# Five-stage pipelined transformer block with softmax key-value projections, causal attention, feed-forward

A Trainium2 kernel in raw Bass, and a series of changes to it. Each change is traced through the code, then its result is given.

Each step of the pipeline works on up to five sequences, one in each of the stages `qkv`, `attn`, `proj`, `mix` and `ffn`, where stage k handles sequence s - k. Every engine runs its own `step` list: the tensor engine does transposes and products into PSUM banks, the scalar engine exponentials and copies, the vector engine statistics, maxima and residuals, the Pool engine reciprocal roots, scaling and additions, and the sync engine moves data. A `Track` is one semaphore per engine and stage that rises by exactly 32 per sequence, so `at` turns a named event of a sequence into a count, and `back` names an earlier sequence. Some tiles exist twice and are chosen by `parity` or, inside a stage, by an index such as `j % 2`; most others that are rewritten are single and rely on a wait for their last reader. The small writes to `pool_gate` and `dve_gate` stand between a wait and the work that follows it.

## The inputs

The reference program's inputs, by name, type and shape:

~~~text
L0_attn_x: float32 [16, 256, 128]
L0_attn_qK: float32 [128, 128]
L0_attn_qV: float32 [128, 128]
L0_attn_kK: float32 [128, 128]
L0_attn_kV: float32 [128, 128]
L0_attn_vK: float32 [128, 128]
L0_attn_vV: float32 [128, 128]
L0_attn_pK: float32 [128, 128]
L0_attn_pV: float32 [128, 128]
L0_attn_fK: float32 [512, 128]
L0_attn_fV: float32 [512, 128]
L0_ffn_W1: float32 [512, 128]
L0_ffn_b1: float32 [512]
L0_ffn_W2: float32 [128, 512]
L0_ffn_b2: float32 [128]
~~~

## The kernel

This version passes the check below. Parts that the changes do not touch are left out, as marked.

~~~python
from contextlib import ExitStack
import concourse.bass as bass
from concourse import mybir
F32 = mybir.dt.float32
F32R = mybir.dt.float32r
BF16 = mybir.dt.bfloat16
ALU = mybir.AluOpType
ACT = mybir.ActivationFunctionType
AX = mybir.AxisListType
P = 128
EPS = 1e-5
MASKED = -1e30
TICKS = 32
class Sequence:
    def __init__(self, number, parity):
        self.number, self.parity = number, parity
    def has_before(self, n):
        return not isinstance(self.number, int) or self.number >= n
    def dmas(self, each, back=0):
        return self.number * (16 * each) + 16 * each * (1 - back)
    def dmas_of_parity(self, back=0):
        return (self.number - self.parity) * 8 + 16 * (1 - back // 2)
class Track:
    def __init__(self, sem, names):
        assert len(names) <= TICKS and len(set(names)) == len(names)
        self.sem, self.names = sem, list(names)
    def done(self, name):
        last = name == self.names[-1]
        return self.sem, TICKS - len(self.names) + 1 if last else 1
    def at(self, seq, name, back=0):
        k = self.names.index(name)
        rise = TICKS if k == len(self.names) - 1 else k + 1
        return self.sem, seq.number * TICKS + (rise - back * TICKS)
def build_block(nc, x, qK, qV, kK, kV, vK, vV, pK, pV, fK, fV, W1, b1, W2, b2, out):
    B, T, C = x.shape
    NP = qK.shape[0]
    NF = fK.shape[0]
    FF = W1.shape[0]
    H = 16
    D = C // H
    NT = T // P
    G = 4
    FC, KC = FF // P, NF // P
    ROWS = 3 * G * D
    SCALE = float(C) ** -0.5
    STAGES = 5
    assert (C, NP, NT, H, D, FC, KC) == (P, P, 2, 16, 8, 4, 4)
    with ExitStack() as ctx:
        def sb(name, shape, dt=F32):
            return ctx.enter_context(nc.sbuf_tensor(name, shape, dt))
        def bank(name):
            return ctx.enter_context(nc.psum_tensor(name, [P, 512], F32))
        def sem(name):
            return ctx.enter_context(nc.semaphore(name))
        def track(name, names):
            return Track(sem(name), names)
        ident = sb("ident", [P, P])
        ident_bf = sb("ident_bf", [P, P], BF16)
        ones = sb("ones", [P, P])
        row_mask = sb("row_mask", [P, G, P], BF16)
        col_mask = sb("col_mask", [P, G, P], BF16)
        block_sel3 = sb("block_sel3", [ROWS, 3, G])
        block_sel = sb("block_sel", [ROWS, G])
        pool_gate = sb("pool_gate", [P, 16])
        dve_gate = sb("dve_gate", [P, 1])
        power = sb("power", [P, 4])
        Kraw = sb("Kraw", [P, 3, C])
        KT_hi = sb("KT_hi", [C, 3 * NP], F32R)
        KT_lo = sb("KT_lo", [C, 3 * NP], F32R)
        Vraw = sb("Vraw", [P, 2, C])
        qkV = sb("qkV", [NP, 2, C])
        vV_sb = sb("vV_sb", [NP, C])
        pK_raw = sb("pK_raw", [NP, C])
# ... lines 74 to 209 left out
        STACKS = 6
        CONSTS = 19
        def dram_rows(a, seq):
            flat = a.rearrange("b t c -> (b t) c")
            return flat[bass.ds(seq.number * T, T), :].rearrange("(t p) c -> p t c", p=P)
        def run_steps(eng, step, after_first=None):
            def at(s, number):
                return [Sequence(number - k, (s - k) % 2) if not isinstance(number, int) or 0 <= s - k < B
                        else None for k in range(STAGES)]
# ... lines 219 to 228 left out
        def in_order(pieces):
            for piece, seq, *more in pieces:
                if seq is not None:
                    piece(seq, *more)
# ... lines 233 to 240 left out
            def load_x(seq):
                if seq.has_before(2):
                    sp.wait_ge(*dve_qkv.at(seq, "x1_1", back=2))
                sp.dma_start(x_in[seq.parity][:], dram_rows(x, seq)).then_inc(x_loaded[seq.parity], 16)
# ... lines 245 to 255 left out
            def move_max(seq):
                sp.wait_ge(*act_attn.at(seq, "max_T"))
                sp.dma_start(q_block[seq.parity][ROWS:ROWS + 1].bitcast(F32), nmaxT[:].bitcast(F32))\
                  .then_inc(max_moved, 16)
            def reload_x(seq):
                if seq.has_before(1):
                    sp.wait_ge(*pool_mix.at(seq, "x2", back=1))
                sp.dma_start(x_again[:], dram_rows(x, seq)).then_inc(x_reloaded, 16)
            def store(seq):
                sp.wait_ge(*pool_ffn.at(seq, "out"))
                sp.dma_start(dram_rows(out, seq), x_out[seq.parity][:]).then_inc(stored[seq.parity], 16)
            def step(qkv, attn, proj, mix, ffn):
                in_order([(load_x, qkv), (reload_x, mix), (move_max, attn), (stack, qkv), (store, ffn)])
# ... lines 269 to 272 left out
        def _(pool):
            for dst, src in ((pK_raw[:], pK), (pV_sb[:], pV),
# ... lines 275 to 279 left out
                             (b2_row[:], b2.rearrange("(a c) -> a c", a=1))):
                nc.gpsimd.dma_start(dst, src).then_inc(late_loads, 16)
            nc.gpsimd.memset(ident[:], 0.0).then_inc(consts, 1)
            nc.gpsimd.memset(ident_bf[:], 0.0).then_inc(consts, 1)
            nc.gpsimd.memset(power[:], -0.5).then_inc(consts, 1)
            nc.gpsimd.memset(row_mask[:], 0.0).then_inc(consts, 1)
            nc.gpsimd.memset(col_mask[:], 0.0).then_inc(consts, 1)
            nc.gpsimd.memset(block_sel3[:], 1.0).then_inc(consts, 1)
            nc.gpsimd.memset(ones[:], 1.0).then_inc(consts, 1)
            pool.wait_ge(consts, 7)
            nc.gpsimd.affine_select(out=ident[:], in_=ident[:], compare_op=ALU.not_equal, fill=1.0, base=0,
                                    pattern=[[-1, P]], channel_multiplier=1).then_inc(consts, 1)
            nc.gpsimd.affine_select(out=ident_bf[:], in_=ident_bf[:], compare_op=ALU.not_equal, fill=1.0,
                                    base=0, pattern=[[-1, P]], channel_multiplier=1).then_inc(consts, 1)
            nc.gpsimd.affine_select(out=row_mask[:], in_=row_mask[:], compare_op=ALU.is_ge, fill=MASKED,
                                    base=0, pattern=[[0, G], [-1, P]], channel_multiplier=1).then_inc(consts, 1)
            nc.gpsimd.affine_select(out=col_mask[:], in_=col_mask[:], compare_op=ALU.is_ge, fill=MASKED,
                                    base=0, pattern=[[0, G], [1, P]], channel_multiplier=-1).then_inc(consts, 1)
            nc.gpsimd.affine_select(out=block_sel3[:], in_=block_sel3[:], compare_op=ALU.is_ge, fill=0.0,
                                    base=0, pattern=[[-G * D, 3], [-D, G]], channel_multiplier=1)\
                .then_inc(consts, 1)
            pool.wait_ge(consts, 12)
            nc.gpsimd.affine_select(out=block_sel3[:], in_=block_sel3[:], compare_op=ALU.is_ge, fill=0.0,
                                    base=D - 1, pattern=[[G * D, 3], [D, G]], channel_multiplier=-1)\
                .then_inc(consts, 1)
            for i in range(2):
                nc.gpsimd.memset(v_head[i][:], 0.0).then_inc(consts, 1)
            pool.wait_ge(consts, 15)
            for i in range(2):
                nc.gpsimd.memset(k_stack[i][ROWS:ROWS + 1, :, :].bitcast(F32), 1.0).then_inc(consts, 1)
            pool.wait_ge(consts, 17)
            for i in range(2):
                nc.gpsimd.memset(v_head[i][:, :, :, D:D + 1], 1.0).then_inc(consts, 1)
            gates = iter(range(1000))
            def gate():
                n = next(gates) % pool_gate.shape[1]
                nc.gpsimd.tensor_tensor(pool_gate[:, n:n + 1], power[:, 0:1], power[:, 0:1], ALU.mult)
            def qkv_rstd(seq):
                pool.wait_ge(*dve_qkv.at(seq, "mv1"))
                if seq.has_before(1):
                    pool.wait_ge(*dve_qkv.at(seq, "ln1", back=1))
                gate()
                mv = q_mv[seq.parity]
                nc.gpsimd.tensor_scalar(q_var[:, 0, :], mv[:, :, 1], 1.0, EPS, ALU.mult, ALU.add)\
                    .then_inc(*pool_qkv.done("var"))
                nc.gpsimd.tensor_scalar(q_var[:, 1, :], mv[:, :, 1], 1.0 + EPS, EPS * EPS, ALU.mult, ALU.add)\
                    .then_inc(*pool_qkv.done("var2"))
                pool.wait_ge(*pool_qkv.at(seq, "var2"))
                if seq.has_before(2):
                    pool.wait_ge(*dve_qkv.at(seq, "x1_1", back=2))
                nc.gpsimd.tensor_tensor(q_rstd[seq.parity][:].rearrange("p a b -> p (a b)"),
                                        q_var[:].rearrange("p a b -> p (a b)"), power[:, 0:4], ALU.pow)\
                    .then_inc(*pool_qkv.done("rstd"))
            def qk_probs(seq, t):
                pool.wait_ge(*dve_qkv.at(seq, f"rsum{t}"))
                if seq.has_before(1):
                    pool.wait_ge(*pe_qkv.at(seq, "qk_prob_T", back=1))
                gate()
                for i, which in enumerate("qk"):
                    nc.gpsimd.tensor_scalar(q_prob[:, t, i, :], q_exp[:, t, i, :], q_rsum[:, t, i:i + 1], 1.0,
                                            ALU.mult, ALU.mult).then_inc(*pool_qkv.done(f"{which}{t}"))
            def q_blocks(seq):
                pool.wait_ge(stacked, seq.dmas(STACKS))
                if seq.has_before(2):
                    pool.wait_ge(*pe_attn.at(seq, "pv3", back=2))
                gate()
                for j in range(G):
                    nc.gpsimd.tensor_scalar(q_block[seq.parity][0:ROWS, G * j:G * j + G, :],
                                            q_stack[:].bitcast(F32), block_sel[:, j:j + 1], 1.0,
                                            ALU.mult, ALU.mult).then_inc(*pool_qkv.done(f"block{j}"))
            def rstd(seq, stage, var_of, names, mv, var, out_, readers):
                pool.wait_ge(*var_of)
                if readers:
                    pool.wait_ge(*readers)
                gate()
                nc.gpsimd.tensor_scalar(var[:], mv[:, :, 1], 1.0, EPS, ALU.mult, ALU.add)\
# ... lines 356 to 358 left out
            def proj_rstd(seq):
                rstd(seq, pool_proj, dve_proj.at(seq, "mv1"), ("var", "rstd"), p_mv, p_var, p_rstd, None)
            def mix_rstd(seq):
                rstd(seq, pool_mix, dve_mix.at(seq, "mv1"), ("var", "rstd"), m_mv, m_var, m_rstd, None)
            def add_x2(seq):
                pool.wait_ge(*dve_mix.at(seq, "ln1"))
                pool.wait_ge(x_reloaded, seq.dmas(1))
                if seq.has_before(2):
                    pool.wait_ge(*pool_ffn.at(seq, "out", back=2))
                nc.gpsimd.tensor_tensor(x2[seq.parity][:], y2_ln[:], x_again[:], ALU.add)\
                    .then_inc(*pool_mix.done("x2"))
            def z_rstd_(seq):
                rstd(seq, pool_mix, dve_mix.at(seq, "zmv1"), ("zvar", "zrstd"), z_mv, z_var, z_rstd, None)
            def ffn_rstd(seq):
                rstd(seq, pool_ffn, dve_ffn.at(seq, "mv1"), ("var", "rstd"), u_mv, u_var, u_rstd, None)
            def add_out(seq):
                pool.wait_ge(*dve_ffn.at(seq, "ln1"))
                if seq.has_before(2):
                    pool.wait_ge(stored[seq.parity], seq.dmas_of_parity(back=2))
                nc.gpsimd.tensor_tensor(x_out[seq.parity][:], u_ln[:], x2[seq.parity][:], ALU.add)\
                    .then_inc(*pool_ffn.done("out"))
            def step(qkv, attn, proj, mix, ffn):
                in_order([(qkv_rstd, qkv), (qk_probs, qkv, 0), (qk_probs, qkv, 1), (mix_rstd, mix), (add_x2, mix),
                          (z_rstd_, mix), (ffn_rstd, ffn), (add_out, ffn), (q_blocks, qkv), (proj_rstd, proj)])
            run_steps(pool, step)
        @block.scalar
        def _(act):
            def copy(dst, src, scale=1.0):
                return nc.scalar.activation(dst, src, ACT.Copy, scale=scale)
# ... lines 388 to 392 left out
                act.wait_ge(pe_prep, 3)
                copy(pKT[:], pf_bank[:, 0:NP], scale=SCALE).then_inc(act_prep, 1)
                act.wait_ge(dve_prep, 7)
                act.wait_ge(pe_prep, 5)
                copy(W1T[:], mix_bank[:]).then_inc(act_prep, 1)
                act.wait_ge(pe_prep, 6)
                copy(W2T[:].rearrange("p a c -> p (a c)"), pv_bank[:]).then_inc(act_prep, 1)
            def qkv_lnT(seq):
                act.wait_ge(*pe_qkv.at(seq, "ln_T"))
                if seq.has_before(1):
                    act.wait_ge(*pe_qkv.at(seq, "logits1", back=1))
                copy(hT_hi[:], qkv_bank[:, 0:T]).then_inc(*act_qkv.done("lnT_hi"))
            def qkv_exp(seq, t):
                act.wait_ge(*dve_qkv.at(seq, f"max{t}"))
                if seq.has_before(1):
                    act.wait_ge(*pool_qkv.at(seq, f"k{t}", back=1))
                    act.wait_ge(*pe_qkv.at(seq, "v_prob_T", back=1))
                for i, which in enumerate("qkv"):
                    nc.scalar.activation(q_exp[:, t, i, :], qkv_bank[:, i * NP:(i + 1) * NP], ACT.Exp,
                                         bias=q_nmax[:, t, i:i + 1], accum_out=q_sum[:, t, i:i + 1])\
                      .then_inc(*act_qkv.done(f"exp{t}{which}"))
            def qk_prob_T(seq):
                act.wait_ge(*pe_qkv.at(seq, "qk_prob_T"))
                copy(qkT_prob[:].rearrange("p a b -> p (a b)"), qkv_bank[:]).then_inc(*act_qkv.done("qk_prob_T"))
            def qk_high(seq):
                act.wait_ge(*pe_qkv.at(seq, "qk"))
                if seq.has_before(1):
                    act.wait_ge(stacked, seq.dmas(STACKS, back=1))
                copy(qk_hi[:].rearrange("p a b -> p (a b)"), qkv_bank[:]).then_inc(*act_qkv.done("qk_hi"))
            def attn_max_T(seq):
                act.wait_ge(*pe_attn.at(seq, "max_T"))
                if seq.has_before(1):
                    act.wait_ge(max_moved, seq.dmas(1, back=1))
                copy(nmaxT[:], pv_bank[0:H, 0:T]).then_inc(*act_attn.done("max_T"))
            def attn_exp(seq, i):
                act.wait_ge(*pe_attn.at(seq, f"col{i}"))
                j, kind = divmod(i, 3)
                if j >= 2:
                    act.wait_ge(*pe_attn.at(seq, f"pv{j - 2}"))
                elif seq.has_before(1):
                    act.wait_ge(*pe_attn.at(seq, f"pv{j + 2}", back=1))
                src = col_bank[i % 2]
                if kind < 2:
                    dst = probs0[j % 2][:, 2 * kind:2 * kind + 2, :].rearrange("p a b -> p (a b)")
                else:
                    dst = probs1[j % 2][:].rearrange("p a b -> p (a b)")
                nc.scalar.activation(dst, src[:], ACT.Exp).then_inc(*act_attn.done(f"exp{i}"))
            def attn_out(seq, half):
                act.wait_ge(*pe_attn.at(seq, f"pv{2 * half + 1}"))
                if seq.has_before(2):
                    act.wait_ge(*pe_proj.at(seq, "att_T1", back=2))
                copy(oT_raw[seq.parity][:, 2 * half:2 * half + 2, :].rearrange("p a b -> p (a b)"), pv_bank[:])\
                    .then_inc(*act_attn.done(f"out{half}"))
            def proj_o_T(seq):
                act.wait_ge(*pe_proj.at(seq, "o_T"))
                if seq.has_before(1):
                    act.wait_ge(*pe_proj.at(seq, "logits", back=1))
                copy(oT[:], pf_bank[:, 0:T]).then_inc(*act_proj.done("o_T"))
            def proj_exp(seq):
                act.wait_ge(*dve_proj.at(seq, "max"))
                if seq.has_before(1):
                    act.wait_ge(*pe_proj.at(seq, "prob_T", back=1))
                for t in range(NT):
                    nc.scalar.activation(p_exp[:, t, :], pf_bank[:, t * NP:(t + 1) * NP], ACT.Exp,
                                         bias=p_nmax[:, t:t + 1], accum_out=p_sum[:, t:t + 1])\
                      .then_inc(*act_proj.done(f"exp{t}"))
            def mix_lnT(seq):
                act.wait_ge(*pe_mix.at(seq, "ln_T"))
                if seq.has_before(1):
                    act.wait_ge(*pe_mix.at(seq, "logits1", back=1))
                copy(fT_hi[:], mix_bank[:, 0:T]).then_inc(*act_mix.done("lnT_hi"))
            def mix_exp(seq, t):
                act.wait_ge(*dve_mix.at(seq, f"max{t}"))
                if seq.has_before(1):
                    act.wait_ge(*pe_mix.at(seq, f"prob_T{t}", back=1))
                nc.scalar.activation(m_exp[:, t, :], mix_bank[:], ACT.Exp, bias=m_nmax[:, t:t + 1],
                                     accum_out=m_sum[:, t:t + 1]).then_inc(*act_mix.done(f"exp{t}"))
            def mix_prob_T(seq, t):
                act.wait_ge(*pe_mix.at(seq, f"prob_T{t}"))
                if seq.has_before(1):
                    act.wait_ge(*pe_mix.at(seq, "out", back=1))
                copy(mT_exp[:, t].rearrange("p a b -> p (a b)"), mix_bank[:]).then_inc(*act_mix.done(f"prob_T{t}"))
            def ffn_zT(seq):
                act.wait_ge(*pe_ffn.at(seq, "z_T"))
                if seq.has_before(1):
                    act.wait_ge(*pe_ffn.at(seq, "up1", back=1))
                copy(zT_hi[:], pf_bank[:, 0:T]).then_inc(*act_ffn.done("zT_hi"))
            def ffn_relu(seq, half):
                act.wait_ge(*pe_ffn.at(seq, f"up{half}"))
                if seq.has_before(1):
                    act.wait_ge(*pe_ffn.at(seq, "down", back=1))
                for i in range(2):
                    a = 2 * half + i
                    nc.scalar.activation(hidden[:, a, :], pf_bank[:, i * T:(i + 1) * T], ACT.Relu,
                                         bias=b1_sb[:, a:a + 1]).then_inc(*act_ffn.done(f"relu{a}"))
            def step(qkv, attn, proj, mix, ffn):
                in_order([
                    (mix_lnT, mix), (mix_exp, mix, 0), (qkv_lnT, qkv), (mix_exp, mix, 1), (ffn_zT, ffn),
                    (qkv_exp, qkv, 0), (mix_prob_T, mix, 0), (proj_o_T, proj), (qkv_exp, qkv, 1),
                    (mix_prob_T, mix, 1), (ffn_relu, ffn, 0), (proj_exp, proj), (qk_prob_T, qkv),
                    (attn_max_T, attn), (qk_high, qkv),
                    (attn_exp, attn, 0),
                    (ffn_relu, ffn, 1), (attn_exp, attn, 1), (attn_exp, attn, 2), (attn_exp, attn, 3),
                    (attn_exp, attn, 4), (attn_exp, attn, 5), (attn_exp, attn, 6), (attn_exp, attn, 7),
                    (attn_exp, attn, 8), (attn_out, attn, 0), (attn_exp, attn, 9), (attn_exp, attn, 10),
                    (attn_exp, attn, 11), (attn_out, attn, 1)])
            run_steps(act, step, prep_rest)
        @block.vector
        def _(dve):
            def flat(ap):
                return ap.rearrange("p a b -> p (a b)")
            dve.wait_ge(first_loads, 16 * 6)
            for i, scale in enumerate((float(D) ** -0.5, 1.0)):
                nc.vector.tensor_scalar(qkV[:, i, :].rearrange("p (j d g) -> p j d g", j=G, d=D, g=G),
                                        Vraw[:, i, :].rearrange("p (j g d) -> p j d g", j=G, d=D, g=G),
                                        scale, None, ALU.mult).then_inc(dve_prep, 1)
            dve.wait_ge(consts, CONSTS)
            nc.vector.tensor_reduce(block_sel[:], block_sel3[:].rearrange("p a b -> p b a"), axis=AX.X,
                                    op=ALU.add).then_inc(dve_prep, 1)
            dve.wait_ge(act_prep, 1)
            nc.vector.scalar_tensor_tensor(KT_lo[:], qkv_bank[:, 0:3 * NP], SCALE, KT_hi[:].bitcast(F32),
                                           ALU.mult, ALU.subtract).then_inc(dve_prep, 1)
            def prep_rest():
                dve.wait_ge(late_loads, 16 * 8)
# ... lines 517 to 521 left out
                nc.vector.scalar_tensor_tensor(fKT_lo[:], mix_bank[:], SCALE, fKT_hi[:].bitcast(F32),
                                               ALU.mult, ALU.subtract).then_inc(dve_prep, 1)
                dve.wait_ge(act_prep, 3)
                dve.wait_ge(pe_prep, 4)
                nc.vector.tensor_scalar(W_thr[:], pf_bank[:, 0:2], 0.5 / (FF * C), 0.5 * EPS, ALU.mult, ALU.add)\
                  .then_inc(dve_prep, 1)
                dve.wait_ge(dve_prep, 8)
                nc.vector.tensor_scalar(W_nthr[:], W_thr[:], -1.0, None, ALU.mult).then_inc(dve_prep, 1)
                nc.vector.tensor_copy(b1_sb[:], pf_bank[:, 2 * P:2 * P + FC]).then_inc(dve_prep, 1)
                for t in range(NT):
# ... lines 532 to 538 left out
                dve.wait_ge(dve_prep, 14)
                nc.vector.tensor_scalar(W_neg[:], W2_raw[:], W_nthr[:, 1:2], None, ALU.is_lt)\
                  .then_inc(dve_prep, 1)
                dve.wait_ge(dve_prep, 15)
                nc.vector.scalar_tensor_tensor(W2_q[:], W2_raw[:], W_thr[:, 1:2], W_neg[:],
                                               ALU.is_gt, ALU.subtract).then_inc(dve_prep, 1)
            def norm_stats(seq, src, stats, mv, stage, prefix=""):
                for t in range(NT):
                    nc.vector.bn_stats(stats[:, t, :], src[:, t, :]).then_inc(*stage.done(f"{prefix}stats{t}"))
                dve.wait_ge(*stage.at(seq, f"{prefix}stats{NT - 1}"))
                nc.vector.memset(dve_gate[:], 0.0)
                for t in range(NT):
                    nc.vector.bn_aggr(mv[:, t, :], stats[:, t, :]).then_inc(*stage.done(f"{prefix}mv{t}"))
            def normalise(dst, src, mv, rstd, t):
                return nc.vector.tensor_scalar(dst, src, mv[:, t, 0:1], rstd[:, t:t + 1], ALU.subtract, ALU.mult)
            def qkv_stats(seq):
                dve.wait_ge(x_loaded[seq.parity], seq.dmas_of_parity())
                norm_stats(seq, x_in[seq.parity], q_stats, q_mv[seq.parity], dve_qkv)
            def qkv_ln(seq):
                dve.wait_ge(*pool_qkv.at(seq, "rstd"))
                if seq.has_before(1):
                    dve.wait_ge(*pe_qkv.at(seq, "ln_T", back=1))
                for t in range(NT):
                    normalise(h_ln[:, t, :], x_in[seq.parity][:, t, :], q_mv[seq.parity],
                              q_rstd[seq.parity][:, 1, :], t).then_inc(*dve_qkv.done(f"ln{t}"))
            def qkv_lnT(seq):
                dve.wait_ge(*act_qkv.at(seq, "lnT_hi"))
                if seq.has_before(1):
                    dve.wait_ge(*pe_qkv.at(seq, "logits1", back=1))
                nc.vector.tensor_tensor(hT_lo[:], qkv_bank[:, 0:T], hT_hi[:].bitcast(F32), ALU.subtract)\
                  .then_inc(*dve_qkv.done("lnT_lo"))
            def qkv_max(seq, t):
                dve.wait_ge(*pe_qkv.at(seq, f"logits{t}"))
                nc.vector.tensor_reduce(q_nmax[:, t, :], qkv_bank[:, 0:3 * NP].rearrange("p (a b) -> p a b", a=3),
                                        axis=AX.X, op=ALU.max, negate=True).then_inc(*dve_qkv.done(f"max{t}"))
            def qkv_rsum(seq, t):
                dve.wait_ge(*act_qkv.at(seq, f"exp{t}v"))
                nc.vector.reciprocal(q_rsum[:, t, :], q_sum[:, t, :]).then_inc(*dve_qkv.done(f"rsum{t}"))
            def qk_low(seq):
                dve.wait_ge(*act_qkv.at(seq, "qk_hi"))
                nc.vector.tensor_tensor(flat(qk_lo[:]), qkv_bank[:], flat(qk_hi[:]).bitcast(F32), ALU.subtract)\
                  .then_inc(*dve_qkv.done("qk_lo"))
            def v_prob_T(seq):
                dve.wait_ge(*pe_qkv.at(seq, "v_prob_T"))
                nc.vector.tensor_copy(vT_prob[:], qkv_bank[:, 0:T]).then_inc(*dve_qkv.done("v_prob_T"))
            def v_out(seq):
                dve.wait_ge(*pe_qkv.at(seq, "v"))
                if seq.has_before(2):
                    dve.wait_ge(*pe_attn.at(seq, "pv3", back=2))
                for t in range(NT):
                    nc.vector.tensor_scalar(v_head[seq.parity][:, t, :, 0:D],
                                            qkv_bank[:, t * P:(t + 1) * P].rearrange("p (h d) -> p h d", d=D),
                                            q_rsum[:, t, 2:3], None, ALU.mult).then_inc(*dve_qkv.done(f"v{t}"))
            def keep_x1(seq):
                for t in range(NT):
                    normalise(x1[seq.parity][:, t, :], x_in[seq.parity][:, t, :], q_mv[seq.parity],
                              q_rstd[seq.parity][:, 0, :], t).then_inc(*dve_qkv.done(f"x1_{t}"))
            def attn_max(seq, i):
                dve.wait_ge(*pe_attn.at(seq, f"row{i}"))
                if i == 0 and seq.has_before(1):
                    dve.wait_ge(*pe_attn.at(seq, "max_T", back=1))
                j, kind = divmod(i, 3)
                src = row_bank[i % 2]
                if kind < 2:
                    h = G * j + 2 * kind
                    nc.vector.tensor_reduce(a_nmax[:, 1, h:h + 2], src[:].rearrange("p (a b) -> p a b", a=2),
                                            axis=AX.X, op=ALU.max, negate=True).then_inc(*dve_attn.done(f"max{i}"))
                else:
                    nc.vector.tensor_reduce(a_nmax[:, 0, G * j:G * j + G], src[:].rearrange("p (a b) -> p a b", a=G),
                                            axis=AX.X, op=ALU.max, negate=True).then_inc(*dve_attn.done(f"max{i}"))
            def proj_o(seq, t):
                dve.wait_ge(*pe_proj.at(seq, f"att_T{t}"))
                if seq.has_before(1):
                    dve.wait_ge(*pe_proj.at(seq, "o_T", back=1))
                heads = pf_bank[:].rearrange("p (h r) -> p h r", r=32)
                nc.vector.reciprocal(o_rsum[:, t, :], heads[:, :, D]).then_inc(*dve_proj.done(f"rsum{t}"))
                dve.wait_ge(*dve_proj.at(seq, f"rsum{t}"))
                nc.vector.tensor_tensor(o_ln[:, t, :].rearrange("p (h d) -> p h d", d=D), heads[:, :, 0:D],
                                        o_rsum[:, t, :].unsqueeze(2).broadcast_to([P, H, D]), ALU.mult)\
                  .then_inc(*dve_proj.done(f"o{t}"))
            def proj_max(seq):
                dve.wait_ge(*pe_proj.at(seq, "logits"))
                nc.vector.tensor_reduce(p_nmax[:], pf_bank[:, 0:T].rearrange("p (a b) -> p a b", a=NT),
                                        axis=AX.X, op=ALU.max, negate=True).then_inc(*dve_proj.done("max"))
            def proj_prob_T(seq):
                dve.wait_ge(*pe_proj.at(seq, "prob_T"))
                nc.vector.tensor_copy(pT_exp[:], pf_bank[:, 0:T]).then_inc(*dve_proj.done("prob_T"))
            def residual(seq, stage, src, rsum, sums, add, dst):
                nc.vector.reciprocal(rsum[:], sums[:]).then_inc(*stage.done("rsum"))
                dve.wait_ge(*stage.at(seq, "rsum"))
                for t in range(NT):
                    nc.vector.scalar_tensor_tensor(dst[:, t, :], src[:, t * P:(t + 1) * P], rsum[:, t:t + 1],
                                                   add[:, t, :], ALU.mult, ALU.add).then_inc(*stage.done(f"y{t}"))
            def proj_y1(seq):
                dve.wait_ge(*pe_proj.at(seq, "out"))
                dve.wait_ge(*dve_qkv.at(seq, "x1_1"))
                residual(seq, dve_proj, pf_bank, p_rsum, p_sum, x1[seq.parity], y1[seq.parity])
                dve.wait_ge(*dve_proj.at(seq, "y1"))
                norm_stats(seq, y1[seq.parity], p_stats, p_mv, dve_proj)
            def proj_ln(seq):
# ... lines 639 to 641 left out
                for t in range(NT):
                    normalise(f_ln[:, t, :], y1[seq.parity][:, t, :], p_mv, p_rstd, t)\
                        .then_inc(*dve_proj.done(f"ln{t}"))
            def mix_lnT(seq):
                dve.wait_ge(*act_mix.at(seq, "lnT_hi"))
                nc.vector.tensor_tensor(fT_lo[:], mix_bank[:, 0:T], fT_hi[:].bitcast(F32), ALU.subtract)\
                  .then_inc(*dve_mix.done("lnT_lo"))
            def mix_max(seq, t):
                dve.wait_ge(*pe_mix.at(seq, f"logits{t}"))
                nc.vector.tensor_reduce(m_nmax[:, t:t + 1], mix_bank[:], axis=AX.X, op=ALU.max, negate=True)\
                  .then_inc(*dve_mix.done(f"max{t}"))
            def mix_y2(seq):
                dve.wait_ge(*pe_mix.at(seq, "out"))
                residual(seq, dve_mix, mix_bank, m_rsum, m_sum, y1[seq.parity], y2)
                dve.wait_ge(*dve_mix.at(seq, "y1"))
                norm_stats(seq, y2, m_stats, m_mv, dve_mix)
            def mix_ln(seq):
                dve.wait_ge(*pool_mix.at(seq, "rstd"))
                if seq.has_before(1):
                    dve.wait_ge(*pool_mix.at(seq, "x2", back=1))
                for t in range(NT):
                    normalise(y2_ln[:, t, :], y2[:, t, :], m_mv, m_rstd, t).then_inc(*dve_mix.done(f"ln{t}"))
            def z_stats_(seq):
                dve.wait_ge(*pool_mix.at(seq, "x2"))
                norm_stats(seq, x2[seq.parity], z_stats, z_mv, dve_mix, "z")
# ... lines 667 to 673 left out
            def ffn_zT(seq):
                dve.wait_ge(*act_ffn.at(seq, "zT_hi"))
                nc.vector.tensor_tensor(zT_lo[:], pf_bank[:, 0:T], zT_hi[:].bitcast(F32), ALU.subtract)\
                  .then_inc(*dve_ffn.done("zT_lo"))
            def ffn_u(seq):
                dve.wait_ge(*pe_ffn.at(seq, "down"))
                nc.vector.tensor_tensor(flat(u[:]), pf_bank[:, 0:NT * C], flat(b2_all[:]), ALU.add)\
                  .then_inc(*dve_ffn.done("u"))
                dve.wait_ge(*dve_ffn.at(seq, "u"))
                norm_stats(seq, u, u_stats, u_mv, dve_ffn)
            def ffn_ln(seq):
                dve.wait_ge(*pool_ffn.at(seq, "rstd"))
                if seq.has_before(1):
                    dve.wait_ge(*pool_ffn.at(seq, "out", back=1))
                for t in range(NT):
                    normalise(u_ln[:, t, :], u[:, t, :], u_mv, u_rstd, t).then_inc(*dve_ffn.done(f"ln{t}"))
            def step(qkv, attn, proj, mix, ffn):
                in_order([
                    (qkv_stats, qkv), (attn_max, attn, 0), (mix_lnT, mix), (attn_max, attn, 1),
                    (proj_o, proj, 0), (qkv_ln, qkv), (attn_max, attn, 2), (mix_max, mix, 0),
                    (proj_o, proj, 1), (attn_max, attn, 3), (qkv_lnT, qkv), (attn_max, attn, 4), (mix_max, mix, 1),
                    (attn_max, attn, 5), (ffn_zT, ffn), (qkv_max, qkv, 0), (attn_max, attn, 6), (attn_max, attn, 7),
                    (qkv_max, qkv, 1), (qkv_rsum, qkv, 0), (attn_max, attn, 8), (attn_max, attn, 9),
                    (proj_max, proj), (qkv_rsum, qkv, 1), (attn_max, attn, 10), (attn_max, attn, 11),
                    (mix_y2, mix), (mix_ln, mix), (qk_low, qkv), (z_stats_, mix), (proj_prob_T, proj),
                    (v_prob_T, qkv), (z_norm, mix), (v_out, qkv), (ffn_u, ffn), (proj_y1, proj), (ffn_ln, ffn),
                    (keep_x1, qkv), (proj_ln, proj)])
            run_steps(dve, step, prep_rest)
        @block.tensor
        def _(pe):
# ... lines 704 to 728 left out
            def transposes(bank_, srcs):
                for i, src in enumerate(srcs):
                    last = nc.tensor.transpose(bank_[:, i * P:(i + 1) * P], src, ident[:])
                return last
            def three_products(out_, hi, lo, w_hi, w_lo):
                mm(out_, hi, w_hi, start=True, stop=False)
                mm(out_, hi, w_lo, start=False, stop=False)
                return mm(out_, lo, w_hi, start=False, stop=True)
# ... lines 737 to 751 left out
            def qk_prob_T(seq):
                pe.wait_ge(*act_qkv.at(seq, "exp1v"))
                pe.wait_ge(*pool_qkv.at(seq, "k1"))
                transposes(qkv_bank, [q_prob[:, t, i, :] for i in range(2) for t in range(NT)])\
                    .then_inc(*pe_qkv.done("qk_prob_T"))
            def qk(seq):
                pe.wait_ge(*act_qkv.at(seq, "qk_prob_T"))
                for i in range(2):
                    last = mm(qkv_bank[:, i * T:(i + 1) * T], qkV[:, i, :], qkT_prob[:, i, :], start=True, stop=True)
                last.then_inc(*pe_qkv.done("qk"))
            def v_prob_T(seq):
                pe.wait_ge(*dve_qkv.at(seq, "qk_lo"))
                transposes(qkv_bank, [q_exp[:, t, 2, :] for t in range(NT)]).then_inc(*pe_qkv.done("v_prob_T"))
# ... lines 765 to 802 left out
            def col(seq, i):
# ... lines 804 to 818 left out
                else:
# ... lines 820 to 822 left out
                    mm(dst[:], ident_bf[:], col_mask[:].rearrange("p a b -> p (a b)"),
                       start=False, stop=True, skip_group_check=True).then_inc(*pe_attn.done(f"col{i}"))
            def pv(seq, j):
                pe.wait_ge(*act_attn.at(seq, f"exp{3 * j + 2}"))
                if j == 0:
                    pe.wait_ge(*act_attn.at(seq, "max_T"))
                    pe.wait_ge(*dve_qkv.at(seq, "v1"))
                if j == 2:
                    pe.wait_ge(*act_attn.at(seq, "out0"))
# ... lines 832 to 835 left out
                for n in range(G):
                    last = mm(dst[32 * n:32 * n + 32, half + P:half + T], v_head[seq.parity][:, 1, G * j + n, :],
                              probs1[j % 2][:, n, :], start=False, stop=True, skip_group_check=True)
                last.then_inc(*pe_attn.done(f"pv{j}"))
            def att_T(seq, t):
                if t == 0:
                    pe.wait_ge(*act_attn.at(seq, "out1"))
                    if seq.has_before(1):
                        pe.wait_ge(*dve_proj.at(seq, "y1", back=1))
                else:
                    pe.wait_ge(*dve_proj.at(seq, "o0"))
                transposes(pf_bank, [oT_raw[seq.parity][:, j, t * P:(t + 1) * P] for j in range(G)])\
                    .then_inc(*pe_proj.done(f"att_T{t}"))
            def z_T(seq, proj):
                pe.wait_ge(*dve_mix.at(seq, "z1"))
                if proj:
                    pe.wait_ge(*dve_proj.at(proj, "o1"))
                else:
                    pe.wait_ge(*dve_proj.at(Sequence(B - 1, 1), "y1"))
                    pe.wait_ge(*dve_ffn.at(seq, "u", back=1))
                transposes(pf_bank, [z_ln[:, t, :] for t in range(NT)]).then_inc(*pe_ffn.done("z_T"))
            def o_T(seq, ffn):
                pe.wait_ge(*dve_proj.at(seq, "o1"))
                if ffn:
                    pe.wait_ge(*dve_ffn.at(ffn, "zT_lo"))
                transposes(pf_bank, [o_ln[:, t, :] for t in range(NT)]).then_inc(*pe_proj.done("o_T"))
            def up(seq, half, proj):
                if half == 0:
                    pe.wait_ge(*dve_ffn.at(seq, "zT_lo"))
                if proj:
                    if half == 0:
                        pe.wait_ge(*act_proj.at(proj, "o_T"))
                    else:
                        pe.wait_ge(*act_proj.at(proj, "exp1"))
                elif half == 1:
                    pe.wait_ge(*act_ffn.at(seq, "relu1"))
                for i in range(2):
                    w = W1T[:, (2 * half + i) * P:(2 * half + i + 1) * P]
                    mm(pf_bank[:, i * T:(i + 1) * T], w, zT_hi[:], start=True, stop=False)
                    last = mm(pf_bank[:, i * T:(i + 1) * T], w, zT_lo[:], start=False, stop=True)
                last.then_inc(*pe_ffn.done(f"up{half}"))
            def proj_logits(seq, ffn):
                pe.wait_ge(*act_proj.at(seq, "o_T"))
                if ffn:
                    pe.wait_ge(*act_ffn.at(ffn, "relu1"))
                for t in range(NT):
                    last = mm(pf_bank[:, t * NP:(t + 1) * NP], oT[:, t * P:(t + 1) * P], pKT[:],
                              start=True, stop=True)
                last.then_inc(*pe_proj.done("logits"))
            def proj_prob_T(seq, ffn):
                pe.wait_ge(*act_proj.at(seq, "exp1"))
                if ffn:
                    pe.wait_ge(*act_ffn.at(ffn, "relu3"))
                transposes(pf_bank, [p_exp[:, t, :] for t in range(NT)]).then_inc(*pe_proj.done("prob_T"))
            def down(seq, proj):
                pe.wait_ge(*act_ffn.at(seq, "relu3"))
# ... lines 892 to 906 left out
            def mix_ln_T(seq):
                pe.wait_ge(*dve_proj.at(seq, "ln1"))
                if seq.has_before(1):
                    pe.wait_ge(*dve_mix.at(seq, "y1", back=1))
                transposes(mix_bank, [f_ln[:, t, :] for t in range(NT)]).then_inc(*pe_mix.done("ln_T"))
# ... lines 912 to 919 left out
            def mix_prob_T(seq, t):
                pe.wait_ge(*(act_mix.at(seq, "exp1") if t == 0 else act_mix.at(seq, "prob_T0")))
                transposes(mix_bank, [m_exp[:, t, a * P:(a + 1) * P] for a in range(KC)])\
                    .then_inc(*pe_mix.done(f"prob_T{t}"))
# ... lines 924 to 930 left out
            def step(qkv, attn, proj, mix, ffn):
                in_order([
                    (row, attn, 0), (mix_ln_T, mix), (row, attn, 1), (att_T, proj, 0), (row, attn, 2),
                    (mix_logits, mix, 0), (row, attn, 3), (qkv_ln_T, qkv), (att_T, proj, 1), (row, attn, 4),
                    (mix_logits, mix, 1), (row, attn, 5), (z_T, ffn, proj), (qkv_logits, qkv, 0), (row, attn, 6),
                    (mix_prob_T, mix, 0), (row, attn, 7), (o_T, proj, ffn), (qkv_logits, qkv, 1), (row, attn, 8),
                    (mix_prob_T, mix, 1), (row, attn, 9), (up, ffn, 0, proj), (row, attn, 10), (mix_out, mix),
                    (row, attn, 11), (proj_logits, proj, ffn), (qk_prob_T, qkv), (max_T, attn), (qk, qkv),
                    (up, ffn, 1, proj),
                    (col, attn, 0), (col, attn, 1), (proj_prob_T, proj, ffn), (v_prob_T, qkv),
                    (col, attn, 2), (col, attn, 3), (down, ffn, proj), (v, qkv), (col, attn, 4), (col, attn, 5),
                    (proj_out, proj, ffn), (pv, attn, 0), (col, attn, 6), (col, attn, 7), (col, attn, 8),
                    (pv, attn, 1), (col, attn, 9), (col, attn, 10), (col, attn, 11), (pv, attn, 2), (pv, attn, 3)])
            run_steps(pe, step, prep_rest)
_INS = ["L0_attn_x", "L0_attn_qK", "L0_attn_qV", "L0_attn_kK", "L0_attn_kV", "L0_attn_vK", "L0_attn_vV",
        "L0_attn_pK", "L0_attn_pV", "L0_attn_fK", "L0_attn_fV", "L0_ffn_W1", "L0_ffn_b1", "L0_ffn_W2", "L0_ffn_b2"]
def kernel(**inputs):
# ... lines 948 to 953 left out
    for name in _INS:
        a = _np.ascontiguousarray(inputs[name])
        arrays[f"in_{name}"] = a
        args.append(nc.dram_tensor(f"in_{name}", a.shape, _mybir.dt.from_np(a.dtype), kind="ExternalInput").ap())
    shape = inputs["L0_attn_x"].shape
    out = nc.dram_tensor("out", shape, _mybir.dt.float32, kind="ExternalOutput").ap()
# ... lines 960 to 963 left out
~~~

## The check

Each version is built for the chip and then run in the instruction-level simulator with its race detector on. The run must end, and the outputs must be finite and agree with the reference within bounds. A version can fail by a data race (a PSUM bank conflict among them), a semaphore race, a deadlock, NaN or inf, wrong values, a read of memory that it has not written, or a refusal by the build. The simulator fills memory that was never written with NaN and refuses most reads of bytes that still belong to an earlier tile.

## Change 1, to the kernel above

~~~diff
--- before.py
+++ after.py
@@ -851,8 +851,7 @@
                 if proj:
                     pe.wait_ge(*dve_proj.at(proj, "o1"))
                 else:
-                    pe.wait_ge(*dve_proj.at(Sequence(B - 1, 1), "y1"))
-                    pe.wait_ge(*dve_ffn.at(seq, "u", back=1))
+                    pe.wait_ge(*dve_ffn.at(seq, "u", back=1)) if seq.has_before(1) else None
                 transposes(pf_bank, [z_ln[:, t, :] for t in range(NT)]).then_inc(*pe_ffn.done("z_T"))
             def o_T(seq, ffn):
                 pe.wait_ge(*dve_proj.at(seq, "o1"))
~~~

When `z_T` runs without a `proj` sequence, it no longer waits for the last sequence's `y1`, and its wait on the previous `u` is now guarded by `has_before(1)`. Two things are to be checked: whether `proj_y1` of the last sequence has finished reading `pf_bank` before `z_T` overwrites it, and whether the previous `ffn_u` read is ordered before those transposes in every draining step.

Stage k takes sequence s - k while `0 <= s - k < B`, so `proj` is s - 2, `mix` s - 3 and `ffn` s - 4. `z_T` lacks `proj` only at s = B + 2 and s = B + 3. In step B + 1, `proj_y1` of sequence B - 1 reads `pf_bank` in `residual`, raises `y1` and waits for it; `proj_ln`, last in the vector `step`, raises `ln1` afterwards on the same `dve_proj`. In step B + 2 `mix` is B - 1, and the tensor `step` places `(mix_ln_T, mix)` ahead of `(z_T, ffn, proj)`. There `pe.wait_ge(*dve_proj.at(seq, "ln1"))` holds the tensor queue until `y1` is past. Both draining calls of `z_T` follow that wait, so they overwrite `pf_bank` after the read.

`ffn_u` reads `pf_bank` and raises `u`. For every number from 1 up, `has_before(1)` is true and the wait on `u` with `back=1` remains. Number 0 has no previous `ffn_u`; its unguarded target would be a rise minus 32, zero or less, which orders nothing. Each draining step keeps the order it needs.

Verdict: it passes the check.

Result: the version passed the check.

## Change 2, to the kernel above

~~~diff
--- before.py
+++ after.py
@@ -427,10 +427,6 @@
             def attn_exp(seq, i):
                 act.wait_ge(*pe_attn.at(seq, f"col{i}"))
                 j, kind = divmod(i, 3)
-                if j >= 2:
-                    act.wait_ge(*pe_attn.at(seq, f"pv{j - 2}"))
-                elif seq.has_before(1):
-                    act.wait_ge(*pe_attn.at(seq, f"pv{j + 2}", back=1))
                 src = col_bank[i % 2]
                 if kind < 2:
                     dst = probs0[j % 2][:, 2 * kind:2 * kind + 2, :].rearrange("p a b -> p (a b)")
~~~

The change removes from `attn_exp` the waits on the `pv` products that last read the probability buffers, leaving only the wait on `col{i}`. Two things are to be checked: whether `col{i}` for `j >= 2` completes only after `pv{j - 2}` has read `probs0` and `probs1`, and whether `col{i}` for `j < 2` completes only after the previous sequence's `pv{j + 2}`.

`attn_exp` writes `probs0[j % 2]` or `probs1[j % 2]` with j = i // 3, so heads group j reuses the buffers of group j - 2. `pv` reads them and raises `pv{j}` on its last matmul. The tensor `step` runs `(pv, attn, 0)` before `(col, attn, 6)`, and `(pv, attn, 1)` before `(col, attn, 9)`. The Trainium skill's TensorE page states that matmuls start and complete in program order; only weight loads are pulled ahead. The ticks of `col6` to `col8` therefore come after that of `pv0`, and those of `col9` to `col11` after that of `pv1`. Waiting for `col{i}` covers the reads for j = 2 and j = 3.

For j below 2, i runs from 0 to 5. The removed line asked `pe_attn` for `pv2` or `pv3` with `back=1`, at most 32n + 32 - 32 = 32n for sequence n. `pe_attn.at(seq, f"col{i}")` names the same semaphore and asks for at least 32n + 1. That count includes all 32 ticks of sequence n - 1, so its last readers are finished too.

Verdict: it passes the check.

Result: the version passed the check.

## Change 3, to the kernel above

~~~diff
--- before.py
+++ after.py
@@ -595,8 +595,6 @@
                               q_rstd[seq.parity][:, 0, :], t).then_inc(*dve_qkv.done(f"x1_{t}"))
             def attn_max(seq, i):
                 dve.wait_ge(*pe_attn.at(seq, f"row{i}"))
-                if i == 0 and seq.has_before(1):
-                    dve.wait_ge(*pe_attn.at(seq, "max_T", back=1))
                 j, kind = divmod(i, 3)
                 src = row_bank[i % 2]
                 if kind < 2:
@@ -608,8 +606,6 @@
                                             axis=AX.X, op=ALU.max, negate=True).then_inc(*dve_attn.done(f"max{i}"))
             def proj_o(seq, t):
                 dve.wait_ge(*pe_proj.at(seq, f"att_T{t}"))
-                if seq.has_before(1):
-                    dve.wait_ge(*pe_proj.at(seq, "o_T", back=1))
                 heads = pf_bank[:].rearrange("p (h r) -> p h r", r=32)
                 nc.vector.reciprocal(o_rsum[:, t, :], heads[:, :, D]).then_inc(*dve_proj.done(f"rsum{t}"))
                 dve.wait_ge(*dve_proj.at(seq, f"rsum{t}"))
~~~

The change removes the vector engine's waits on the previous sequence's `max_T` in `attn_max` and `o_T` in `proj_o`. Two things are to be checked: whether the wait on `row{i}` orders every write of `a_nmax` after the previous `max_T` has read it, and whether the wait on `att_T{t}` orders the writes of `o_ln` after the previous `o_T` transposes.

`attn_max` writes a part of `a_nmax` for each i from 0 to 11, and every call starts with `dve.wait_ge(*pe_attn.at(seq, f"row{i}"))`. By `Track.at` this asks `pe_attn` for 32n plus a rise of at least 1 in sequence n. The removed line, for i = 0, asked the same semaphore for `max_T` with `back=1`: 32n plus a rise of at most 32, minus 32, so at most 32n. A count of 32n + 1 has passed that value, and the other eleven calls have a bound of at least 32n + 1 of their own. Every write of `a_nmax` follows the previous `max_T`.

`proj_o` writes `o_ln`, and `o_T` reads it in `transposes(pf_bank, [o_ln[:, t, :] for t in range(NT)])`, raising `o_T` on `pe_proj` with the last transpose. The removed line asked for that tick of sequence n - 1, at most 32n. `pe_proj.at(seq, f"att_T{t}")` asks `pe_proj` for at least 32n + 1 for either t. Both writes of `o_ln` thus wait until the previous transposes have completed.

Verdict: it passes the check.

Result: the version passed the check.

## Change 4, on top of change 1

~~~diff
--- before.py
+++ after.py
@@ -61,7 +61,7 @@
         col_mask = sb("col_mask", [P, G, P], BF16)
         block_sel3 = sb("block_sel3", [ROWS, 3, G])
         block_sel = sb("block_sel", [ROWS, G])
-        pool_gate = sb("pool_gate", [P, 16])
+        pool_gate = sb("pool_gate", [P, 1])
         dve_gate = sb("dve_gate", [P, 1])
         power = sb("power", [P, 4])
         Kraw = sb("Kraw", [P, 3, C])
@@ -310,10 +310,8 @@
             pool.wait_ge(consts, 17)
             for i in range(2):
                 nc.gpsimd.memset(v_head[i][:, :, :, D:D + 1], 1.0).then_inc(consts, 1)
-            gates = iter(range(1000))
             def gate():
-                n = next(gates) % pool_gate.shape[1]
-                nc.gpsimd.tensor_tensor(pool_gate[:, n:n + 1], power[:, 0:1], power[:, 0:1], ALU.mult)
+                nc.gpsimd.tensor_tensor(pool_gate[:], power[:, 0:1], power[:, 0:1], ALU.mult)
             def qkv_rstd(seq):
                 pool.wait_ge(*dve_qkv.at(seq, "mv1"))
                 if seq.has_before(1):
@@ -487,11 +485,10 @@
                                          bias=b1_sb[:, a:a + 1]).then_inc(*act_ffn.done(f"relu{a}"))
             def step(qkv, attn, proj, mix, ffn):
                 in_order([
-                    (mix_lnT, mix), (mix_exp, mix, 0), (qkv_lnT, qkv), (mix_exp, mix, 1), (ffn_zT, ffn),
-                    (qkv_exp, qkv, 0), (mix_prob_T, mix, 0), (proj_o_T, proj), (qkv_exp, qkv, 1),
-                    (mix_prob_T, mix, 1), (ffn_relu, ffn, 0), (proj_exp, proj), (qk_prob_T, qkv),
-                    (attn_max_T, attn), (qk_high, qkv),
-                    (attn_exp, attn, 0),
+                    (mix_lnT, mix), (qkv_lnT, qkv), (mix_exp, mix, 0), (qkv_exp, qkv, 0), (ffn_zT, ffn),
+                    (mix_exp, mix, 1), (qkv_exp, qkv, 1), (proj_o_T, proj), (mix_prob_T, mix, 0), (ffn_relu, ffn, 0),
+                    (qk_prob_T, qkv), (mix_prob_T, mix, 1), (proj_exp, proj), (attn_max_T, attn), (attn_exp, attn, 0),
+                    (qk_high, qkv),
                     (ffn_relu, ffn, 1), (attn_exp, attn, 1), (attn_exp, attn, 2), (attn_exp, attn, 3),
                     (attn_exp, attn, 4), (attn_exp, attn, 5), (attn_exp, attn, 6), (attn_exp, attn, 7),
                     (attn_exp, attn, 8), (attn_out, attn, 0), (attn_exp, attn, 9), (attn_exp, attn, 10),
@@ -545,9 +542,9 @@
             def norm_stats(seq, src, stats, mv, stage, prefix=""):
                 for t in range(NT):
                     nc.vector.bn_stats(stats[:, t, :], src[:, t, :]).then_inc(*stage.done(f"{prefix}stats{t}"))
-                dve.wait_ge(*stage.at(seq, f"{prefix}stats{NT - 1}"))
-                nc.vector.memset(dve_gate[:], 0.0)
-                for t in range(NT):
+                for t in range(NT):
+                    dve.wait_ge(*stage.at(seq, f"{prefix}stats{t}"))
+                    nc.vector.memset(dve_gate[:], 0.0)
                     nc.vector.bn_aggr(mv[:, t, :], stats[:, t, :]).then_inc(*stage.done(f"{prefix}mv{t}"))
             def normalise(dst, src, mv, rstd, t):
                 return nc.vector.tensor_scalar(dst, src, mv[:, t, 0:1], rstd[:, t:t + 1], ALU.subtract, ALU.mult)
~~~

The change shrinks `pool_gate` to one column written by every `gate`, reorders the scalar engine's `step`, and gives each `bn_aggr` its own wait and gate. Two things are to be checked: whether repeated unsynchronised writes of the same `pool_gate` column are ordered, and whether the new scalar order of `qkv_exp`, `ffn_zT` and `mix_exp` forms no wait cycle with the vector and tensor orders.

`gate` now writes the single column of `pool_gate` and carries no `then_inc`. `(qk_probs, qkv, 1)` follows `(qk_probs, qkv, 0)`; its gate waits for `rsum1`, whose printed waits `exp1v`, `max1` and `logits1` do not name the first gate, so the two writes are unordered. On the scalar engine `qkv_exp` for t = 0 precedes `ffn_zT` and waits for `max0`. The vector `step` has `(ffn_zT, ffn)`, which waits for `zT_hi`, ahead of `(qkv_max, qkv, 0)`. A step with both sequences closes a circle, first possible at s = 4.

A third place is reached sooner, in `qkv_stats` at s = 0. `norm_stats` issues both `bn_stats`, waits for `stats0`, writes `dve_gate`, waits for `stats1` and writes `dve_gate` again. `stats1` is raised by an instruction issued before the first memset, and that memset raises nothing, so the two writes race. `mv1`, for which `qkv_rstd` waits, is raised behind both, so all pool gates come later. Both memsets write 0.0; on a chip this race alone would do no harm.

Verdict: it fails with a data race.

Result: the version failed with a data race.

~~~text
RaceCondition: Single-core race (core 0)
WRITE(dve_gate) without proper synchronization with prior op WRITE(dve_gate) which is DVE instruction #7, but this WRITE is only synchronized with DVE instructions through #6.
Prior Instruction I-1806 : DVE Memset wait:S[dve_qkv]>=1 out=[dt.float32@dve_gate_set:[[1, 128], [1, 1]]] mode=Const constant=0 
Current Instruction I-1809 : DVE Memset wait:S[dve_qkv]>=2 out=[dt.float32@dve_gate_set:[[1, 128], [1, 1]]] mode=Const constant=0 
~~~

## Change 5, on top of change 2

~~~diff
--- before.py
+++ after.py
@@ -316,8 +316,6 @@
                 nc.gpsimd.tensor_tensor(pool_gate[:, n:n + 1], power[:, 0:1], power[:, 0:1], ALU.mult)
             def qkv_rstd(seq):
                 pool.wait_ge(*dve_qkv.at(seq, "mv1"))
-                if seq.has_before(1):
-                    pool.wait_ge(*dve_qkv.at(seq, "ln1", back=1))
                 gate()
                 mv = q_mv[seq.parity]
                 nc.gpsimd.tensor_scalar(q_var[:, 0, :], mv[:, :, 1], 1.0, EPS, ALU.mult, ALU.add)\
@@ -399,8 +397,6 @@
                 copy(W2T[:].rearrange("p a c -> p (a c)"), pv_bank[:]).then_inc(act_prep, 1)
             def qkv_lnT(seq):
                 act.wait_ge(*pe_qkv.at(seq, "ln_T"))
-                if seq.has_before(1):
-                    act.wait_ge(*pe_qkv.at(seq, "logits1", back=1))
                 copy(hT_hi[:], qkv_bank[:, 0:T]).then_inc(*act_qkv.done("lnT_hi"))
             def qkv_exp(seq, t):
                 act.wait_ge(*dve_qkv.at(seq, f"max{t}"))
@@ -470,13 +466,9 @@
                 copy(mT_exp[:, t].rearrange("p a b -> p (a b)"), mix_bank[:]).then_inc(*act_mix.done(f"prob_T{t}"))
             def ffn_zT(seq):
                 act.wait_ge(*pe_ffn.at(seq, "z_T"))
-                if seq.has_before(1):
-                    act.wait_ge(*pe_ffn.at(seq, "up1", back=1))
                 copy(zT_hi[:], pf_bank[:, 0:T]).then_inc(*act_ffn.done("zT_hi"))
             def ffn_relu(seq, half):
                 act.wait_ge(*pe_ffn.at(seq, f"up{half}"))
-                if seq.has_before(1):
-                    act.wait_ge(*pe_ffn.at(seq, "down", back=1))
                 for i in range(2):
                     a = 2 * half + i
                     nc.scalar.activation(hidden[:, a, :], pf_bank[:, i * T:(i + 1) * T], ACT.Relu,
@@ -591,8 +583,6 @@
                               q_rstd[seq.parity][:, 0, :], t).then_inc(*dve_qkv.done(f"x1_{t}"))
             def attn_max(seq, i):
                 dve.wait_ge(*pe_attn.at(seq, f"row{i}"))
-                if i == 0 and seq.has_before(1):
-                    dve.wait_ge(*pe_attn.at(seq, "max_T", back=1))
                 j, kind = divmod(i, 3)
                 src = row_bank[i % 2]
                 if kind < 2:
@@ -604,8 +594,6 @@
                                             axis=AX.X, op=ALU.max, negate=True).then_inc(*dve_attn.done(f"max{i}"))
             def proj_o(seq, t):
                 dve.wait_ge(*pe_proj.at(seq, f"att_T{t}"))
-                if seq.has_before(1):
-                    dve.wait_ge(*pe_proj.at(seq, "o_T", back=1))
                 heads = pf_bank[:].rearrange("p (h r) -> p h r", r=32)
                 nc.vector.reciprocal(o_rsum[:, t, :], heads[:, :, D]).then_inc(*dve_proj.done(f"rsum{t}"))
                 dve.wait_ge(*dve_proj.at(seq, f"rsum{t}"))
~~~

The change removes previous-sequence waits from `qkv_rstd`, `qkv_lnT`, `ffn_zT`, `ffn_relu`, `attn_max` and `proj_o`. Two things are to be checked: whether the wait on `mv1` in `qkv_rstd` still orders the writes of `q_var` after the previous `rstd` computation has read it, and whether each other function's remaining tensor-engine wait covers the previous readers of `hT_hi`, `zT_hi`, `hidden`, `a_nmax` and `o_ln`.

Pool writes `q_var` twice in `qkv_rstd`, and its `ALU.pow` instruction reads it and raises `rstd`. On the vector engine `qkv_ln` waits for that `rstd` before it raises `ln1` on `dve_qkv`. The removed line asked for `ln1` with `back=1`, at most 32n + 32 - 32 = 32n. The kept `pool.wait_ge(*dve_qkv.at(seq, "mv1"))` asks the same semaphore for at least 32n + 1. It includes the previous `ln1`, hence the previous read of `q_var`.

The other five waits pair up in the same semaphore. On `pe_qkv`, `ln_T` stays and `logits1` goes, for `hT_hi`. On `pe_ffn`, `z_T` stays and `up1` goes, for `zT_hi`; `up{half}` stays and `down` goes, for `hidden`. On `pe_attn`, `row{i}` stays and `max_T` goes, for `a_nmax`. On `pe_proj`, `att_T{t}` stays and `o_T` goes, for `o_ln`. Each removed target had `back=1` and so was at most 32n; each remaining one belongs to sequence n and is at least 32n + 1. Every earlier reader stays covered.

Verdict: it passes the check.

Result: the version passed the check.

## Change 6, to the kernel above

~~~diff
--- before.py
+++ after.py
@@ -61,7 +61,7 @@
         col_mask = sb("col_mask", [P, G, P], BF16)
         block_sel3 = sb("block_sel3", [ROWS, 3, G])
         block_sel = sb("block_sel", [ROWS, G])
-        pool_gate = sb("pool_gate", [P, 16])
+        pool_gate = sb("pool_gate", [P, 1])
         dve_gate = sb("dve_gate", [P, 1])
         power = sb("power", [P, 4])
         Kraw = sb("Kraw", [P, 3, C])
~~~

The change reduces `pool_gate` from sixteen columns to one, so the modulo in `gate` selects the same column every time. Two things are to be checked: whether successive `gate` writes to that column are ordered without a semaphore between them, and whether no instruction depends on `pool_gate` holding separate results for different gates.

`gate` computes `n = next(gates) % pool_gate.shape[1]`; with one column n is 0 each time, and the `tensor_tensor` carries no `then_inc`. In the pool `step`, `(qk_probs, qkv, 1)` directly follows `(qk_probs, qkv, 0)`. Between their two gates stand the products that raise `q0` and `k0`, and the wait for `rsum1` on `dve_qkv`. `qkv_rsum` waits for `exp1v`, `qkv_exp` for `max1` and `qkv_max` for `logits1`. `qkv_exp` names `k1` only with `back=1`, and `qk_prob_T`, which waits for the current `k1`, is queued behind `(qkv_logits, qkv, 1)`. In the printed lines this chain reaches back to Pool's `rstd`, issued before the first of these two gates, and not to that gate. `rsum1` can arrive with the first write still open, so the second write of column 0 races with it.

All gates multiply `power[:, 0:1]` by itself, -0.5 times -0.5, and the work behind them reads `mv`, `q_exp`, `q_rsum` or `q_stack`. No separate results are needed. Both writes put 0.25 in the column, so a chip would not be harmed; the race detector's rule is what breaks.

Verdict: it fails with a data race.

Result: the version failed with a data race.

~~~text
RaceCondition: Single-core race (core 0)
WRITE(pool_gate) without proper synchronization with prior op WRITE(pool_gate) which is Pool instruction #37, but this WRITE is only synchronized with Pool instructions through #36.
Prior Instruction I-317 :  PL TensorTensor wait:S[dve_qkv]>=10 out=[dt.float32@pool_gate_set:[[1, 128], [1, 1]]] in=[dt.float32@power_set:[[4, 128], [1, 1]], dt.float32@power_set:[[4, 128], [1, 1]]] op=AluOpType.mult 
Current Instruction I-321 :  PL TensorTensor wait:S[dve_qkv]>=11 out=[dt.float32@pool_gate_set:[[1, 128], [1, 1]]] in=[dt.float32@power_set:[[4, 128], [1, 1]], dt.float32@power_set:[[4, 128], [1, 1]]] op=AluOpType.mult 
~~~

## Change 7, on top of change 5

~~~diff
--- before.py
+++ after.py
@@ -466,20 +466,23 @@
                 copy(mT_exp[:, t].rearrange("p a b -> p (a b)"), mix_bank[:]).then_inc(*act_mix.done(f"prob_T{t}"))
             def ffn_zT(seq):
                 act.wait_ge(*pe_ffn.at(seq, "z_T"))
+                if seq.has_before(1):
+                    act.wait_ge(*pe_ffn.at(seq, "up1", back=1))
                 copy(zT_hi[:], pf_bank[:, 0:T]).then_inc(*act_ffn.done("zT_hi"))
             def ffn_relu(seq, half):
                 act.wait_ge(*pe_ffn.at(seq, f"up{half}"))
+                if seq.has_before(1):
+                    act.wait_ge(*pe_ffn.at(seq, "down", back=1))
                 for i in range(2):
                     a = 2 * half + i
                     nc.scalar.activation(hidden[:, a, :], pf_bank[:, i * T:(i + 1) * T], ACT.Relu,
                                          bias=b1_sb[:, a:a + 1]).then_inc(*act_ffn.done(f"relu{a}"))
             def step(qkv, attn, proj, mix, ffn):
                 in_order([
-                    (mix_lnT, mix), (mix_exp, mix, 0), (qkv_lnT, qkv), (mix_exp, mix, 1), (ffn_zT, ffn),
-                    (qkv_exp, qkv, 0), (mix_prob_T, mix, 0), (proj_o_T, proj), (qkv_exp, qkv, 1),
-                    (mix_prob_T, mix, 1), (ffn_relu, ffn, 0), (proj_exp, proj), (qk_prob_T, qkv),
-                    (attn_max_T, attn), (qk_high, qkv),
-                    (attn_exp, attn, 0),
+                    (mix_lnT, mix), (qkv_lnT, qkv), (mix_exp, mix, 0), (qkv_exp, qkv, 0), (ffn_zT, ffn),
+                    (mix_exp, mix, 1), (qkv_exp, qkv, 1), (proj_o_T, proj), (mix_prob_T, mix, 0), (ffn_relu, ffn, 0),
+                    (qk_prob_T, qkv), (mix_prob_T, mix, 1), (proj_exp, proj), (attn_max_T, attn), (attn_exp, attn, 0),
+                    (qk_high, qkv),
                     (ffn_relu, ffn, 1), (attn_exp, attn, 1), (attn_exp, attn, 2), (attn_exp, attn, 3),
                     (attn_exp, attn, 4), (attn_exp, attn, 5), (attn_exp, attn, 6), (attn_exp, attn, 7),
                     (attn_exp, attn, 8), (attn_out, attn, 0), (attn_exp, attn, 9), (attn_exp, attn, 10),
@@ -533,9 +536,9 @@
             def norm_stats(seq, src, stats, mv, stage, prefix=""):
                 for t in range(NT):
                     nc.vector.bn_stats(stats[:, t, :], src[:, t, :]).then_inc(*stage.done(f"{prefix}stats{t}"))
-                dve.wait_ge(*stage.at(seq, f"{prefix}stats{NT - 1}"))
-                nc.vector.memset(dve_gate[:], 0.0)
-                for t in range(NT):
+                for t in range(NT):
+                    dve.wait_ge(*stage.at(seq, f"{prefix}stats{t}"))
+                    nc.vector.memset(dve_gate[:], 0.0)
                     nc.vector.bn_aggr(mv[:, t, :], stats[:, t, :]).then_inc(*stage.done(f"{prefix}mv{t}"))
             def normalise(dst, src, mv, rstd, t):
                 return nc.vector.tensor_scalar(dst, src, mv[:, t, 0:1], rstd[:, t:t + 1], ALU.subtract, ALU.mult)
@@ -583,6 +586,8 @@
                               q_rstd[seq.parity][:, 0, :], t).then_inc(*dve_qkv.done(f"x1_{t}"))
             def attn_max(seq, i):
                 dve.wait_ge(*pe_attn.at(seq, f"row{i}"))
+                if i == 0 and seq.has_before(1):
+                    dve.wait_ge(*pe_attn.at(seq, "max_T", back=1))
                 j, kind = divmod(i, 3)
                 src = row_bank[i % 2]
                 if kind < 2:
~~~

The change restores the waits in `ffn_zT`, `ffn_relu` and `attn_max`, reorders the scalar engine's `step`, and makes `norm_stats` wait and gate once per tile. Two things are to be checked: whether each `bn_aggr` is ordered after the `bn_stats` write of its own `stats` tile, and whether the scalar engine's `qkv_exp` and `ffn_zT` order is free of a wait cycle with the vector engine's order.

`bn_stats` of tile t raises `stats{t}`, and `dve.wait_ge(*stage.at(seq, f"{prefix}stats{t}"))` stands ahead of the `bn_aggr` that reads `stats[:, t, :]`. Each aggregate follows its own statistics. On the scalar engine `qkv_exp` for t = 0 now precedes `ffn_zT` and waits for `max0`. The vector `step` runs `(ffn_zT, ffn)`, which waits for `zT_hi`, ahead of `(qkv_max, qkv, 0)`, which raises `max0`. A step with both sequences closes a circle, first possible at s = 4.

A third place is met at s = 0, in `qkv_stats`, the first entry of the vector `step`. `norm_stats` issues both `bn_stats`, waits for `stats0`, writes `dve_gate`, issues `bn_aggr`, waits for `stats1` and writes `dve_gate` again. The tick `stats1` belongs to an instruction issued before the first memset, and that memset has no `then_inc`. The Trainium skill's VectorE page calls the pipeline drain no data-visibility fence, so issue order alone does not order the pair and the second write races with the first. Both write 0.0, so a chip would not be harmed by this race.

Verdict: it fails with a data race.

Result: the version failed with a data race.

~~~text
RaceCondition: Single-core race (core 0)
WRITE(dve_gate) without proper synchronization with prior op WRITE(dve_gate) which is DVE instruction #7, but this WRITE is only synchronized with DVE instructions through #6.
Prior Instruction I-1686 : DVE Memset wait:S[dve_qkv]>=1 out=[dt.float32@dve_gate_set:[[1, 128], [1, 1]]] mode=Const constant=0 
Current Instruction I-1689 : DVE Memset wait:S[dve_qkv]>=2 out=[dt.float32@dve_gate_set:[[1, 128], [1, 1]]] mode=Const constant=0 
~~~
